# A change to a kernel

A Trainium2 kernel in raw Bass. Each change is traced through the code before it is run; then its result is given, and at the end why.

## The inputs

From the reference program:

~~~python
kernel_name = 'mk_xattn_seq_d1_seqx_r2_5eebc4'
~~~

The reference program's inputs, by name, type and shape:

~~~text
x: float32 [2, 2048, 512]
ctx_768: float32 [2, 77, 384]
mask_BxS2_if1: int32 [2, 77]
L0_xattn_Wq: float32 [512, 4096]
L0_xattn_Wk: float32 [384, 4096]
L0_xattn_Wv: float32 [384, 4096]
L0_xattn_Wo: float32 [4096, 512]
L0_xattn_gamma: float32 [512]
L0_xattn_beta: float32 [512]
~~~

## The kernel

This version passes the check below. Parts that the changes do not touch are left out, as marked.

~~~python
from contextlib import ExitStack
import concourse.bass as bass
from concourse import mybir
F32 = mybir.dt.float32
F32R = mybir.dt.float32r
I32 = mybir.dt.int32
ALU = mybir.AluOpType
ACT = mybir.ActivationFunctionType
AX_X = mybir.AxisListType.X
P = 128
BANK = 512
EPS = 1e-5
DMA_INC = 16
HALF_LOWEST = -3.0e38
PAD_FROM = 96
STRIP = 32
# ... lines 17 to 20 left out
        self.model = self.model_t * P
        self.ctx_t = ctx_t.shape[1]
        self.toks = ctx_t.shape[2]
        self.batches, self.keys = mask.shape
        self.heads = w_proj.shape[0]
        self.dim = w_proj.shape[2] * P
        self.dim_t = self.dim // P
        self.row = self.heads * self.keys
        self.half = self.row // 2
# ... lines 30 to 35 left out
        self.rest = self.keys - self.main
        self.rest_toks = self.batches * self.rest
        self.rest_rows = self.heads * self.rest
        self.key_t = -(-self.row // P)
        self.per_batch = self.tiles // self.batches
# ... lines 41 to 44 left out
def build(nc, x_tiles, x_rows, ctx_t, wk, wq_t, wv, wo, mask, gamma, beta, out):
    s = Shapes(x_tiles, ctx_t, wk, wo, mask)
    T, H, USES = s.tiles, s.heads, 2 * s.heads
    W_RING, XT_RING, X_RING, OUT_RING = 3, 2, 3, 3
# ... lines 49 to 51 left out
    FREE_VW = 3
    FULL_PROJ, FULL_OUT = 3, 2
    RESTS_OF_VECTOR = (USES - 1,)
    STRIPS = P // STRIP
    NPAIRS = T // 2
    A11, A12, A22, S1, S2, S3, S4 = range(7)
    T1, T2, T4, T3 = range(4)
    PRODUCTS, SPLITS, COMBINED = 7, 4, 5
    KT = s.model_t // 2
    T_ORDER = (T1, T3, T2, T4)
    T_STEPS = {T1: 3, T3: 5, T2: 6, T4: 8}
    T_PARTS = [(n, b) for b in range(s.batches) for n in T_ORDER]
    t_no = {part: n + 1 for n, part in enumerate(T_PARTS)}
    assert CHUNK == 2 and s.per_batch % 2 == 0
    with ExitStack() as stack:
        def sb(name, shape, dt=F32):
            return stack.enter_context(nc.sbuf_tensor(name, shape, dt))
        def sem(name):
            return stack.enter_context(nc.semaphore(name))
# ... lines 71 to 85 left out
        with ExitStack() as late:
            def lt(name, shape, dt=F32):
                return late.enter_context(nc.sbuf_tensor(name, shape, dt))
# ... lines 89 to 98 left out
        with ExitStack() as raw:
            w_proj_sb = [raw.enter_context(nc.sbuf_tensor(f"w_proj{n}", [P, s.dim_t, s.ctx_t, P], F32))
                         for n in range(W_RING)]
            w_out_sb = [raw.enter_context(nc.sbuf_tensor(f"w_out{n}", [P, s.model_t, s.dim_t, P], F32))
# ... lines 103 to 108 left out
        rest = [sb(f"rest{n}", [P, 2, s.toks]) for n in range(2)]
# ... lines 110 to 114 left out
        w_proj_hi, wo_lo_odd, t_sb = [], [], []
        def vw_and_proj(name, n):
            with ExitStack() as early:
                early.enter_context(nc.sbuf_tensor(f"vw_first{n}", [P, FREE_VW, s.batches, s.model], F32R))
                w_proj_hi.append(early.enter_context(nc.sbuf_tensor(f"w_proj_hi{n}", [P, s.dim_t, s.ctx_t, P], F32R)))
            with ExitStack() as early:
                early.enter_context(nc.sbuf_tensor(f"vw_taken{n}", [P, FREE_VW, s.batches, s.model], F32R))
                if n == 0:
                    t_sb.extend(early.enter_context(nc.sbuf_tensor(f"t_sb{b}", [P, KT, s.kept_half], F32))
                                for b in range(s.batches + 1))
                else:
                    wo_lo_odd.append(early.enter_context(nc.sbuf_tensor("wo_lo_odd", [P, s.model_t, s.dim_t, P], F32R)))
            return sb(name, [P, s.key_t, s.batches, s.model], F32R)
        vw_hi = vw_and_proj("vw_hi", 0)
        vw_lo = vw_and_proj("vw_lo", 1)
        with ExitStack() as spare:
            first_keys = spare.enter_context(nc.sbuf_tensor("first_keys", [P, s.dim_t, s.toks], F32))
        xt_in = [sb(f"xt_in{n}", [P, CHUNK, s.model]) for n in range(XT_RING)]
        t_hi0 = sb("t_hi0", [P, 3, KT, s.kept_half], F32R)
        sb("gap11", [P, 3 * KT * (s.half - s.kept_half)])
        t_lo0 = sb("t_lo0", [P, 3, KT, s.kept_half], F32R)
        sb("gap12", [P, 3 * KT * (s.half - s.kept_half)])
# ... lines 137 to 145 stand in the diff
        neg_max = [sb(f"neg_max{n}", [P, H]) for n in range(2)]
        sums = [sb(f"sums{n}", [P, H]) for n in range(2)]
        inv_sums = sb("inv_sums", [P, H])
        stats = sb("stats", [P, 1, 6])
# ... lines 150 to 152 left out
        with ExitStack() as early:
            def et(name, shape, dt=F32):
                return early.enter_context(nc.sbuf_tensor(name, shape, dt))
            w_out_hi = [et("w_out_hi0", [P, s.model_t, s.dim_t, P], F32R), w_out_hi1]
            with ExitStack() as parts:
                second_keys = parts.enter_context(nc.sbuf_tensor("second_keys", [P, s.kept_row], F32))
            wo_lo_late = et("wo_lo_late", [P, s.model_t, s.dim_t, P], F32R)
            v_rest = [et(f"v_rest{n}", [P, s.dim_t, STRIP]) for n in range(2)]
            ctx_turned = et("ctx_turned", [P, s.ctx_t, s.toks])
            rest_rows = et("rest_rows", [P, s.batches, s.model])
# ... lines 163 to 180 left out
        pairs = [stack.enter_context(nc.psum_tensor(f"pair{n}", [P, 2, 512], F32)) for n in range(4)]
# ... lines 182 to 190 left out
        HALF_HEADS = s.heads // 2
        slots_a = bank_a[:, 0:HALF_HEADS * s.slot].rearrange("p (h k) -> p h k", k=s.slot)
        scores_a, kept_a = slots_a[:, :, 0:s.keys], slots_a[:, :, 0:s.kept]
        ps_vw, ps_strips = pairs[2][:, 0, 0:s.model], pairs[2][:, 1, 0:P]
        sum_z, sum_w = pairs[1][:, :, 0:s.kept_half], pairs[3][:, :, 0:s.kept_half]
# ... lines 196 to 203 left out
        ld_rest = [sem(f"ld_rest{n}") for n in range(2)]
        stored = [sem(f"stored{n}") for n in range(OUT_RING)]
        stored_last = sem("stored_last")
        pe_proj, pe_outp = sem("pe_proj"), sem("pe_outp")
        pe_pt, pe_out = sem("pe_pt"), sem("pe_out")
        pe_last, pe_prod = sem("pe_last"), sem("pe_prod")
        act_ctx_hi, act_p_hi, act_o_hi = sem("act_ctx_hi"), sem("act_p_hi"), sem("act_o_hi")
        act_kv_hi, act_a_hi, act_strip, act_vw_hi = sem("act_kv_hi"), sem("act_a_hi"), sem("act_strip"), sem("act_vw_hi")
        act_exp, act_pt_hi = sem("act_exp"), sem("act_pt_hi")
        act_scaled, act_t_hi, act_xo_hi, act_s1 = sem("act_scaled"), sem("act_t_hi"), sem("act_xo_hi"), sem("act_s1")
        act_x = sem("act_x")
        act_exp_a, act_seed, pe_open = sem("act_exp_a"), sem("act_seed"), sem("pe_open")
        dve_mask, dve_ctx_lo, dve_o_lo = sem("dve_mask"), sem("dve_ctx_lo"), sem("dve_o_lo")
        dve_kv_lo, dve_rest = sem("dve_kv_lo"), sem("dve_rest")
        dve_a_lo, dve_vw_lo = sem("dve_a_lo"), sem("dve_vw_lo")
        dve_max, dve_inv, dve_prob = sem("dve_max"), sem("dve_inv"), sem("dve_prob")
        dve_pt_lo, dve_resid, dve_stats, dve_mv = sem("dve_pt_lo"), sem("dve_resid"), sem("dve_stats"), sem("dve_mv")
        dve_ve, dve_rows, dve_t, dve_t_lo = sem("dve_ve"), sem("dve_rows"), sem("dve_t"), sem("dve_t_lo")
        dve_comb, dve_half_max = sem("dve_comb"), sem("dve_half_max")
        dve_rel, dve_first_keys, dve_last_key = sem("dve_rel"), sem("dve_first_keys"), sem("dve_last_key")
        dve_centred, dve_pad, dve_last = sem("dve_centred"), sem("dve_pad"), sem("dve_last")
# ... lines 225 to 227 left out
        pool_o_lo, pool_v_rest, pool_turned = sem("pool_o_lo"), sem("pool_v_rest"), sem("pool_turned")
# ... lines 229 to 237 left out
        def first(pair, u):
# ... lines 239 to 265 left out
        def half_cols(w, half):
            return w[:, 2 * half:2 * half + 2, :, :]
# ... lines 268 to 280 left out
        def split_before(u):
            return sum(not whole_out(v) for v in range(u))
        def rests_before(u, of_vector):
            return 2 * sum(not whole_out(v) and by_vector(v) == of_vector for v in range(u))
        def by_vector(u):
            return u < H or u in RESTS_OF_VECTOR
        def values(u, k, low):
            at = low * s.toks + s.rest
# ... lines 289 to 296 left out
        def place(h, b):
            return h ^ b
        def values_lo(u):
            return wo_lo_even if (u - H) % 2 == 0 else wo_lo_odd[0] if u < H + 5 else wo_lo_late
# ... lines 301 to 313 left out
            return nth_product(p, 4 if p < 2 else 5)
        def use_w_out(u):
            return use(u - (W_RING if u % W_RING == 0 else 0), W_RING)
# ... lines 317 to 323 stand in the diff
                    (y, hi[1][1], lo[1][1], ALU.add), (w, y, z, ALU.subtract),
# ... lines 325 to 331 stand in the diff
            return range(T_STEPS[T_ORDER[at - 1]] if at else 0, T_STEPS[n])
        def t_done(n, b):
            ahead = [part for part in T_PARTS if t_no[part] <= t_no[n, b]]
            return sum(len(steps_of(m)) for m, _ in ahead)
        def batch_of(p):
            return 2 * p // s.per_batch
        kv_scale = [float(s.dim) ** -0.5] * H + [1.0] * H
        block = stack.enter_context(nc.Block())
        @block.sync
        def _(sp):
            xt_v = x_tiles.rearrange("t p k q -> p t (k q)")
            x_v = x_rows.rearrange("(t p) n -> p t n", p=P)
            def load_xt(c):
                if c < XT_RING:
                    sp.wait_ge(dve_first_keys, 2)
                else:
                    sp.wait_ge(act_xo_hi, SPLITS * (c - XT_RING + 1))
                    sp.wait_ge(pool_sum, 4 * (c - XT_RING + 1))
                    sp.wait_ge(pool_xo_lo, SPLITS * (c - XT_RING + 1))
                sp.dma_start(xt_in[c % XT_RING][:, :, :], xt_v[:, CHUNK * c:CHUNK * (c + 1), :])\
                  .then_inc(ld_xt[c % XT_RING], DMA_INC)
            def load_x(c):
                if c >= X_RING:
                    sp.wait_ge(dve_resid, CHUNK * (c - X_RING + 1))
                sp.dma_start(x_in[c % X_RING][:, :, :], x_v[:, CHUNK * c:CHUNK * (c + 1), :])\
                  .then_inc(ld_x[c % X_RING], DMA_INC)
            def load_w_proj(u):
                src = (wk, wv)[u // H][u % H]
                if u >= W_RING:
                    sp.wait_ge(pe_proj, 2 * (u - W_RING + 1))
                if u == 0:
                    for m in range(1, s.dim_t, 2):
                        sp.dma_start(tile_cols(w_proj_sb[0], m), tile_cols(src, m)).then_inc(ld_first[m], DMA_INC)
                elif u == 1:
                    for m in range(1, s.dim_t, 2):
                        sp.dma_start(tile_cols(w_proj_sb[1], m), tile_cols(src, m)).then_inc(ld_second[m], DMA_INC)
                else:
                    sp.dma_start(w_proj_sb[u % W_RING][:, :, :, :], src).then_inc(ld_w_proj[u % W_RING], DMA_INC)
            def load_w_out(u):
                src = (wq_t, wo)[u // H][u % H]
                if u >= W_RING:
                    sp.wait_ge(pe_outp, 2 * (u - W_RING + 1))
                if u == 0:
                    for half in range(2):
                        sp.dma_start(half_cols(w_out_sb[0], half), half_cols(src, half)).then_inc(ld_third[half], DMA_INC)
                else:
# ... lines 378 to 389 stand in the diff
                if u + 1 < USES:
                    load_w_proj(u + 1)
                if u == 1:
                    sp.wait_ge(pe_proj, 1)
                load_w_out(u)
                if u >= H + W_RING:
                    move_strips(u - H - W_RING)
                if u == H:
                    sp.dma_start(gamma_sb[:, :], gamma.partition_broadcast(P)).then_inc(ld_gamma, DMA_INC)
                    sp.dma_start(beta_sb[:, :], beta.partition_broadcast(P)).then_inc(ld_beta, DMA_INC)
                if H + 2 <= u < H + 2 + XT_RING:
                    load_xt(u - H - 2)
            for h in range(H - W_RING, H):
                move_strips(h)
            sp.wait_ge(pe_outp, 2 * USES)
            for c in range(X_RING):
                load_x(c)
            for i in range(T + OUT_RING):
# ... lines 408 to 412 left out
                if t == LAST:
                    sp.wait_ge(dve_last, 2)
                    sp.dma_start(out[t * P:(t + 1) * P, 0:COLS], out_sb[t % OUT_RING][:, 0:COLS])\
                      .then_inc(stored[t % OUT_RING], DMA_INC)
                elif t >= 0:
                    sp.wait_ge(pool_out, t + 1)
                    if t == LAST - 1:
                        sp.wait_ge(dve_last, 1)
                    sp.dma_start(out[t * P:(t + 1) * P, :], out_sb[t % OUT_RING][:, :])\
                      .then_inc(stored[t % OUT_RING], DMA_INC)
            for n in range(OUT_RING):
                sp.wait_ge(stored[n], DMA_INC * len(range(n, T, OUT_RING)))
            sp.wait_ge(stored_last, DMA_INC)
        @block.tensor
        def _(pe):
# ... lines 428 to 472 left out
            def out_product_full(u):
# ... lines 474 to 477 left out
                for m in range(s.model_t):
                    half = m // 2
                    if u == 0 and m % 2 == 0:
                        pe.wait_ge(ld_third[half], DMA_INC)
                    elif m == 0:
                        pe.wait_ge(ld_w_out[u % W_RING], use_w_out(u))
                    if u > 0 and m % 2 == 0:
                        pe.wait_ge(dve_a_lo, 2 * (u - 1) + half + 1)
# ... lines 486 to 488 left out
            def out_product(u):
                wait_kv(u, 1)
                for m in range(s.model_t):
                    half = m // 2
                    if m % 2 == 0:
                        pe.wait_ge(act_o_hi, 2 * split_before(u) + half + 1)
                        pe.wait_ge(dve_o_lo, rests_before(u, True) + half + 1)
                        pe.wait_ge(dve_a_lo, 2 * (u - 1) + half + 1)
                    mm = short_product(ps_outp[half], m % 2, w_out_hi[u % 2], w_out_lo[u % W_RING],
                                       kv_split(u), m, s.dim_t)
                    if m % 2:
                        mm.then_inc(pe_outp, 1)
            def value_product(u):
                h = u - H
                hi, lo = wide(w_out_hi[u % 2]), wide(values_lo(u))
                wait_kv(u, 1)
                if h == 0:
                    pe.wait_ge(dve_a_lo, 2 * H)
                else:
                    pe.wait_ge(dve_vw_lo, 2 * h)
# ... lines 509 to 516 stand in the diff
                                       stop=(k == s.dim_t - 1 and n == len(passes) - 1))
                mm.then_inc(pe_outp, 1)
            def value_strips(u):
                h, w = u - H, wide(w_out_sb[u % W_RING])
                pe.wait_ge(pool_v_rest, h + 1)
                pe.wait_ge(ld_w_out[u % W_RING], use_w_out(u))
                if h == 0:
                    pe.wait_ge(dve_a_lo, 2 * H)
                else:
                    pe.wait_ge(act_strip, h)
                for k in range(s.dim_t):
                    for g in range(STRIPS):
                        mm = pe.matmul(ps_strips[g * STRIP:(g + 1) * STRIP, :], v_rest[u % 2][:, k, :],
                                       w[:, k, g * P:(g + 1) * P], start=(k == 0), stop=(k == s.dim_t - 1))
# ... lines 531 to 541 left out
            def open_bank_a():
                taken = HALF_HEADS * s.slot
                pe.wait_ge(act_t_hi, len(T_PARTS))
                pe.wait_ge(dve_t_lo, len(T_PARTS))
# ... lines 546 to 569 left out
            def last_products(p):
# ... lines 571 to 575 left out
                product(p, kept_heads(bank_b[:, 0:s.kept_half]), A22, t_at(t_hi, a_hi, T4, b), t_at(t_lo, a_lo, T4, b), False)
            def transpose_prob(i):
# ... lines 578 to 580 left out
                else:
                    pe.wait_ge(dve_vw_lo, 2 * H)
                    pe.wait_ge(act_strip, H)
                for j in range(s.key_t - 1):
                    pe.transpose(ps_pt[:, j // 4, (j % 4) * P:(j % 4 + 1) * P], mains_of(prob[i % 2][:, :])[:, j, :],
                                 identity[:, :])
                j = s.key_t - 1
                mm = pe.transpose(ps_pt[0:s.rest_rows, j // 4, (j % 4) * P:(j % 4 + 1) * P],
                                  prob_rest[i % 2][:, :], identity[:, :])
# ... lines 590 to 595 stand in the diff
                hi, lo = pt_hi[i % 2], pt_lo[i % 2]
                passes = [(hi, vw_hi), (hi, vw_lo), (lo, vw_hi)]
                for j in range(s.key_t):
                    for n, (ps, v) in enumerate(passes):
                        mm = pe.matmul(ps_out[:, i % 2, 0:s.model], ps[:, j, :], v[:, j, b, :],
                                       start=(j == 0 and n == 0),
                                       stop=(j == s.key_t - 1 and n == len(passes) - 1))
                mm.then_inc(pe_out, 1)
            def last_out_rows():
                b = LAST // s.per_batch
# ... lines 606 to 608 left out
                passes = [(hi, vw_hi), (hi, vw_lo), (lo, vw_hi)]
# ... lines 610 to 618 left out
            pe.wait_ge(ld_ctx, DMA_INC)
            project_full(0)
            for u in range(USES):
# ... lines 622 to 631 left out
                elif u < USES - 1:
# ... lines 633 to 641 left out
            product_s3(0)
            last_products(0)
            first_products(1)
            product_on_a(1)
# ... lines 646 to 652 stand in the diff
                a = 2 * p
                first_products(p)
                transpose_prob(a - 2)
                out_rows(a - 3)
# ... lines 657 to 667 left out
        def _(act):
            for w, ld, to in ((wk[0], ld_first, w_proj_sb[0]), (wk[1], ld_second, w_proj_sb[1])):
                for m in range(0, s.dim_t, 2):
                    act.dma_start(tile_cols(to, m), tile_cols(w, m)).then_inc(ld[m], DMA_INC)
            act.dma_start(mask_sb[:, :], mask.rearrange("b k -> (b k)").partition_broadcast(P)).then_inc(ld_mask, DMA_INC)
            def round_rel():
                act.wait_ge(dve_rel, 1)
                act.activation(rel_split[:, :, 0:s.kept_toks], ctx_rel[:, :, :], ACT.Copy).then_inc(act_ctx_hi, 1)
            def round_w_proj(u):
                act.wait_ge(ld_w_proj[u % W_RING], use_w_proj(u))
                if u >= FULL_PROJ + 2:
                    act.wait_ge(pe_proj, 2 * (u - 1))
                for half in range(2):
                    act.activation(half_cols(w_proj_hi[u % 2], half), half_cols(w_proj_sb[u % W_RING], half),
                                   ACT.Copy).then_inc(act_p_hi, 1)
            def round_w_out(u):
                act.wait_ge(ld_w_out[u % W_RING], use_w_out(u))
                if u > FULL_OUT:
                    act.wait_ge(pe_outp, 2 * (u - 1))
                for half in range(2):
                    act.activation(half_cols(w_out_hi[u % 2], half), half_cols(w_out_sb[u % W_RING], half),
                                   ACT.Copy).then_inc(act_o_hi, 1)
            def round_kv(u):
                if u >= 2:
                    act.wait_ge(pe_outp, 2 * (u - 1))
                to = first_keys if u == 0 else kv_full[u] if whole_out(u) else kv_split(u)
                toks = s.toks if u == 0 else toks_of(u)
                for half in range(2):
                    act.wait_ge(pe_proj, 2 * u + half + 1)
                    act.activation(to[:, 2 * half:2 * half + 2, 0:toks], whole_proj(u, half),
                                   ACT.Copy, scale=kv_scale[u]).then_inc(act_kv_hi, 1)
            def take_out_product(u, half):
                act.wait_ge(pe_outp, 2 * u + half + 1)
                act.activation(head_cols(a_hi, half, u), by_batch(first(ps_outp[half], u)), ACT.Copy).then_inc(act_a_hi, 1)
            def split_vw(h):
                act.wait_ge(pe_outp, main_done(h))
# ... lines 704 to 725 stand in the diff
                    act.wait_ge(dve_rows, s.batches)
                else:
                    act.wait_ge(act_exp_a, p)
                act.activation(scores_a, mask_bias[:, batch_of(p), :].rearrange("p (h k) -> p h k", k=s.keys),
                               ACT.Copy).then_inc(act_seed, 1)
            def exps_first(p):
                i = 2 * p
                act.wait_ge(dve_half_max, p + 1)
                for h in range(H):
# ... lines 735 to 739 left out
                    at = h % HALF_HEADS * s.keys
# ... lines 741 to 752 left out
            def round_t(n, b):
                act.wait_ge(dve_t, t_done(n, b))
                act.activation(t_at(t_hi, a_hi, n, b), t_sum(n, b), ACT.Copy).then_inc(act_t_hi, 1)
            def round_blocks(p):
                c = p
                act.wait_ge(ld_xt[c % XT_RING], use(c, XT_RING))
                if p >= 2:
                    act.wait_ge(pe_prod, PRODUCTS * (p - 1))
                elif p == 1:
                    act.wait_ge(pe_outp, 2 * (USES - 2))
                else:
                    act.wait_ge(pe_proj, 2 * (USES - 1))
                act.activation(xo_hi[p % 2][:, A11:A12 + 1, :, :],
                               xt_in[c % XT_RING][:, 0, :].rearrange("p (b k q) -> p b k q", b=2, q=P),
                               ACT.Copy).then_inc(act_xo_hi, 1)
                act.activation(xo_hi[p % 2][:, A22, :, :], block_of(c, 1, 1), ACT.Copy).then_inc(act_xo_hi, 1)
            def round_sums(p):
                act.wait_ge(pool_sum, 4 * p + 2)
                act.activation(xo_hi[p % 2][:, S1:S2 + 1, :, :], x_sum[:, 0:2, :, :], ACT.Copy).then_inc(act_xo_hi, 1)
                act.wait_ge(pool_sum, 4 * p + 4)
                act.activation(xo_hi[p % 2][:, S3:S4 + 1, :, :], x_sum[:, 2:4, :, :], ACT.Copy).then_inc(act_xo_hi, 1)
            def copy_s1(p):
# ... lines 775 to 777 left out
                act.activation(kept_heads(s1[:, :]), kept_a, ACT.Copy).then_inc(act_s1, 1)
            def split_pt(i):
# ... lines 780 to 782 left out
                act.activation(pt_hi[i % 2][:, :, :], pt_blocks, ACT.Copy).then_inc(act_pt_hi, 1)
            def scale(i):
# ... lines 785 to 787 left out
                act.activation(c, c, ACT.Copy, scale=rstd[i % 2][:, 0:1]).then_inc(act_scaled, 1)
            def scale_first_half(i):
# ... lines 790 to 792 left out
                act.activation(c, c, ACT.Copy, scale=rstd[i % 2][:, 0:1]).then_inc(act_scaled, 1)
            def last_x():
# ... lines 795 to 798 left out
                act.activation(last_ab, halves_of(x_in[c % X_RING][:, LAST % CHUNK, :]), ACT.Copy).then_inc(act_x, 1)
            round_rel()
            round_kv(0)
            for u in range(USES):
                if u + 1 < USES and u >= H:
                    round_w_out(u + 1)
                if u + 1 < USES:
# ... lines 806 to 836 stand in the diff
            exps_second(0)
            split_pt(0)
            round_blocks(2)
# ... lines 840 to 845 stand in the diff
                copy_s1(p)
                split_pt(a - 2)
                if p > 2:
                    scale(a - 4)
                if p + 1 < NPAIRS:
                    round_blocks(p + 1)
                    round_sums(p + 1)
# ... lines 853 to 865 left out
            act.dma_start(out[LAST * P:T * P, COLS:s.model], out_sb[LAST % OUT_RING][:, COLS:s.model])\
               .then_inc(stored_last, DMA_INC)
        @block.vector
        def _(dve):
            def relate_ctx():
                dve.wait_ge(ld_ctx, DMA_INC)
# ... lines 872 to 877 left out
            def split_rel():
                dve.wait_ge(act_ctx_hi, 1)
                dve.tensor_tensor(rel_split[:, :, s.kept_toks:2 * s.kept_toks], ctx_rel[:, :, :],
                                  rel_split[:, :, 0:s.kept_toks].bitcast(F32), ALU.subtract).then_inc(dve_ctx_lo, 1)
# ... lines 882 to 893 left out
            def split_w_out(u):
                to = w_out_lo[u % W_RING] if u < H else values_lo(u)
                for half in range(2):
                    dve.wait_ge(act_o_hi, 2 * split_before(u) + half + 1)
                    dve.tensor_tensor(half_cols(to, half), half_cols(w_out_sb[u % W_RING], half),
                                      half_cols(w_out_hi[u % 2], half).bitcast(F32), ALU.subtract)\
                       .then_inc(dve_o_lo, 1)
# ... lines 901 to 904 left out
            def split_kv(u):
                for half in range(2):
# ... lines 907 to 909 left out
                    if whole(u):
                        dve.scalar_tensor_tensor(out=tiles[:, :, toks:2 * toks], in0=whole_proj(u, half),
                                                 scalar=kv_scale[u], in1=tiles[:, :, 0:toks].bitcast(F32),
                                                 op0=ALU.mult, op1=ALU.subtract).then_inc(dve_kv_lo, 1)
                        continue
                    r = next_rest()[:, :, 0:toks]
                    dve.scalar_tensor_tensor(out=r, in0=first(ps_proj[half], u), scalar=kv_scale[u],
                                             in1=tiles[:, :, 0:toks].bitcast(F32), op0=ALU.mult,
                                             op1=ALU.subtract).then_inc(dve_rest, 1)
# ... lines 919 to 922 left out
            def take_out_product(u, half):
                pair = ps_outp[half]
                if u < FULL_OUT:
                    dve.wait_ge(act_a_hi, 2 * u + half + 1)
                    dve.tensor_tensor(head_cols(a_lo, half, u), by_batch(first(pair, u)),
                                      head_cols(a_hi, half, u).bitcast(F32), ALU.subtract).then_inc(dve_a_lo, 1)
                else:
                    r = by_batch(next_rest()[:, :, 0:s.kept_toks])
                    dve.wait_ge(act_a_hi, 2 * u + half + 1)
                    dve.tensor_tensor(r, by_batch(first(pair, u)), head_cols(a_hi, half, u).bitcast(F32), ALU.subtract)\
                       .then_inc(dve_rest, 1)
                    dve.wait_ge(dve_rest, rests[0])
                    dve.tensor_tensor(head_cols(a_lo, half, u), by_batch(second(pair, u)), r, ALU.add)\
                       .then_inc(dve_a_lo, 1)
            def split_vw(h):
                for n in range(2):
                    dve.wait_ge(act_vw_hi, 2 * h + n + 1)
                    dve.tensor_tensor(vw_half(vw_lo, h, n), ps_vw[n * s.main:(n + 1) * s.main, :],
                                      vw_half(vw_hi, h, n).bitcast(F32), ALU.subtract).then_inc(dve_vw_lo, 1)
            def split_rest(b):
                dve.wait_ge(act_vw_hi, 2 * H + b + 1)
                dve.tensor_tensor(vw_lo[0:s.rest_rows, s.key_t - 1, b, :], rest_rows[0:s.rest_rows, b, :],
                                  vw_hi[0:s.rest_rows, s.key_t - 1, b, :].bitcast(F32), ALU.subtract)\
                   .then_inc(dve_vw_lo, 1)
            def clear_pad(v):
                dve.wait_ge(pe_proj, 2 * H)
                dve.memset(v[PAD_FROM:P, s.key_t - 1, :, :].bitcast(F32), 0.0).then_inc(dve_pad, 1)
            def bias_rows():
                dve.wait_ge(dve_mask, 1)
                for b in range(s.batches):
# ... lines 953 to 972 stand in the diff
                                  t_at(t_hi, a_hi, n, b).bitcast(F32), ALU.subtract).then_inc(dve_t_lo, 1)
            def combine_first(p):
                add_u2(p)
# ... lines 976 to 988 left out
            def last_key_bias(p, heads):
                at = batch_of(p) * s.keys + s.kept
# ... lines 991 to 1001 left out
            def max_of(to, src):
                return dve.tensor_reduce(to, src, AX_X, ALU.max, negate=True)
# ... lines 1004 to 1008 left out
                if p > 0:
                    dve.wait_ge(act_exp, a - 1)
                max_of(neg_max[a % 2][:, 0:HALF_HEADS], scores_a).then_inc(dve_half_max, 1)
# ... lines 1012 to 1017 stand in the diff
                dve.tensor_tensor(kept_of(c12[:, :]), kept_heads(bank_d[:, 0:s.kept_half]), kept_heads(w2), ALU.add)\
                   .then_inc(dve_comb, 1)
                dve.wait_ge(dve_comb, COMBINED * p + 4)
# ... lines 1021 to 1045 left out
            def split_pt(i):
                dve.wait_ge(act_pt_hi, i + 1)
                dve.tensor_tensor(pt_lo[i % 2][:, :, :], pt_blocks, pt_hi[i % 2][:, :, :].bitcast(F32),
                                  ALU.subtract).then_inc(dve_pt_lo, 1)
            def residual(i):
# ... lines 1051 to 1054 left out
                if i == 0:
                    dve.wait_ge(ld_gamma, DMA_INC)
# ... lines 1057 to 1059 left out
            def layer_norm(i):
                moments(i)
                centre(i, ps_out[:, i % 2, 0:s.model])
            def moments(i):
                y = ps_out[:, i % 2, 0:s.model]
# ... lines 1065 to 1070 left out
            def add_eps(i):
                mv = mean_var[i % 2]
                dve.wait_ge(dve_mv, i + 1)
                if i >= 2:
                    dve.wait_ge(pool_rstd, i - 1)
                dve.tensor_scalar(var_eps[i % 2][:, :], mv[:, 1:2], EPS, None, ALU.add).then_inc(dve_ve, 1)
            def centre(i, y):
                mv = mean_var[i % 2]
                if i >= 2:
                    dve.wait_ge(pool_out, i - 1)
                dve.scalar_tensor_tensor(out=centred[i % 2][:, :], in0=y, scalar=mv[:, 0:1], in1=gamma_sb[:, :],
                                         op0=ALU.subtract, op1=ALU.mult).then_inc(dve_centred, 1)
            def finish(i, cols):
                last = i % OUT_RING
                dve.wait_ge(pool_rstd, i + 1)
                dve.wait_ge(dve_centred, i + 1)
                dve.wait_ge(stored[last], DMA_INC * (i // OUT_RING))
                dve.scalar_tensor_tensor(out=out_sb[last][:, cols], in0=centred[i % 2][:, cols],
# ... lines 1089 to 1093 left out
            def last_centre():
# ... lines 1095 to 1099 left out
                dve.scalar_tensor_tensor(out=halves_of(centred[LAST % 2][:, :]), in0=last_ab, scalar=mv[:, 0:1],
                                         in1=halves_of(gamma_sb[:, :]), op0=ALU.subtract, op1=ALU.mult)\
                   .then_inc(dve_centred, 1)
            relate_ctx()
            split_rel()
# ... lines 1105 to 1110 stand in the diff
                    take_out_product(u, 0)
                    if not whole_out(u + 1) and by_vector(u + 1):
# ... lines 1113 to 1151 stand in the diff
            combine_c22(1)
            split_pt(0)
            normalise(1)
            combine_c12(1)
# ... lines 1156 to 1159 left out
            moments(0)
            for p in range(2, NPAIRS):
                a = 2 * p
                if p == 2:
                    normalise(a - 1)
                    combine_first(p)
                    split_pt(a - 2)
                    centre(0, ps_out[:, 0, 0:s.model])
                else:
                    combine_first(p)
                    normalise(a - 1)
                    split_pt(a - 2)
                residual(a - 3)
                moments(a - 3)
                combine_c22(p)
                max_c11(p)
                centre(a - 3, ps_out[:, (a - 3) % 2, 0:s.model])
# ... lines 1177 to 1179 left out
                normalise(a)
                residual(a - 2)
                moments(a - 2)
                if p == NPAIRS - 1:
# ... lines 1184 to 1189 stand in the diff
            residual(T - 2)
            layer_norm(T - 2)
            last_moments(0)
            finish(LAST - 1, slice(COLS, s.model))
# ... lines 1194 to 1196 left out
            finish(LAST, slice(COLS, s.model))
        @block.gpsimd
        def _(pool):
# ... lines 1200 to 1210 left out
            def shift(i):
                pool.wait_ge(act_scaled, i + 1)
                if i >= OUT_RING:
                    pool.wait_ge(stored[i % OUT_RING], DMA_INC * (i // OUT_RING))
                pool.tensor_tensor(out_sb[i % OUT_RING][:, :], centred[i % 2][:, :], beta_sb[:, :], ALU.add)\
                    .then_inc(pool_out, 1)
            def shift_first_half(i):
                pool.wait_ge(act_scaled, i + 1)
                pool.wait_ge(stored[i % OUT_RING], DMA_INC * (i // OUT_RING))
                pool.tensor_tensor(out_sb[i % OUT_RING][:, 0:COLS], centred[i % 2][:, 0:COLS], beta_sb[:, 0:COLS],
                                   ALU.add).then_inc(pool_out, 1)
            def block_sums(p):
# ... lines 1223 to 1234 left out
                pool.tensor_tensor(sum2, sum1, a11, ALU.subtract).then_inc(pool_sum, 1)
                pool.tensor_tensor(sum3, a11, a21, ALU.subtract).then_inc(pool_sum, 1)
                pool.wait_ge(pool_sum, 4 * p + 2)
                pool.tensor_tensor(sum4, a12, sum2, ALU.subtract).then_inc(pool_sum, 1)
            def split_block(p, block, count, rounded):
# ... lines 1240 to 1242 left out
                elif p == 1:
                    pool.wait_ge(pe_outp, 2 * USES)
                else:
                    pool.wait_ge(pe_proj, 2 * USES)
# ... lines 1247 to 1250 left out
                pool.tensor_tensor(xo_lo[p % 2][:, blocks, :, :], src, xo_hi[p % 2][:, blocks, :, :].bitcast(F32),
                                   ALU.subtract).then_inc(pool_xo_lo, 1)
            def split_sums(p, block, rounded):
                pool.wait_ge(act_xo_hi, SPLITS * p + rounded)
                blocks, at = slice(block, block + 2), block - S1
                pool.tensor_tensor(xo_lo[p % 2][:, blocks, :, :], x_sum[:, at:at + 2, :, :],
                                   xo_hi[p % 2][:, blocks, :, :].bitcast(F32), ALU.subtract).then_inc(pool_xo_lo, 1)
            for v in v_rest:
                pool.memset(v[:, :, s.rest_toks:STRIP], 0.0)
            pool.wait_ge(ld_ctx, DMA_INC)
            for b in range(s.batches):
                pool.tensor_copy(ctx_turned[:, :, (1 - b) * s.keys:(2 - b) * s.keys],
                                 ctx_sb[:, :, b * s.keys:(b + 1) * s.keys]).then_inc(pool_turned, 1)
            for u in (v for v in range(USES) if not whole(v)):
                for half in range(2):
                    pool.wait_ge(act_p_hi, 2 * rounded_before(u) + half + 1)
                    pool.tensor_tensor(half_cols(w_proj_lo[u % W_RING], half), half_cols(w_proj_sb[u % W_RING], half),
                                       half_cols(w_proj_hi[u % 2], half).bitcast(F32), ALU.subtract)\
# ... lines 1269 to 1278 stand in the diff
                    pool.wait_ge(pe_outp, 2 * (u - 1))
                pool.tensor_tensor(v_rest[u % 2][:, :, 0:s.rest_toks].rearrange("p m (n k) -> p m n k", n=2),
                                   rest_values(u, 0), rest_values(u, 1), ALU.add)\
                    .then_inc(pool_v_rest, 1)
                if u == USES - 2:
# ... lines 1284 to 1288 left out
            pool.wait_ge(ld_beta, DMA_INC)
# ... lines 1290 to 1313 left out
def kernel(x, ctx_768, mask_BxS2_if1, L0_xattn_Wq, L0_xattn_Wk, L0_xattn_Wv, L0_xattn_Wo, L0_xattn_gamma,
# ... lines 1315 to 1318 left out
    batches, queries, model = x.shape
# ... lines 1320 to 1352 left out
~~~

## The check

Each version is built for the chip and then run in the instruction-level simulator with its race detector on. The run must end, and the outputs must be finite and agree with the reference within bounds. A version can fail by a data race, a semaphore race, a deadlock, NaN or inf, wrong values, a read of memory that it has not written, or a refusal by the build. The simulator fills memory that was never written with NaN and refuses most reads of bytes that still belong to an earlier tile.

## Change 1, to the kernel above

~~~diff
--- before.py
+++ after.py
@@ -137,9 +137,9 @@
         t_hi1 = sb("t_hi1", [P, 3, KT, s.kept_half], F32R)
         sb("gap13", [P, 3 * KT * (s.half - s.kept_half)])
         t_hi, t_lo = [t_hi0, t_hi1], [t_lo0, t_lo1]
+        with ExitStack() as early:
+            strip_sb = [early.enter_context(nc.sbuf_tensor(f"strip_sb{n}", [P, s.model], F32)) for n in range(2)]
         c12 = sb("c12", [P, s.half])
-        with ExitStack() as early:
-            strip_sb = [early.enter_context(nc.sbuf_tensor(f"strip_sb{n}", [P, P], F32)) for n in range(2)]
         prob_rest = [sb(f"prob_rest{n}", [P, s.rest_rows]) for n in range(2)]
         sb("gap2", [P, 288 - 2 * s.rest_rows])
         prob1 = sb("prob1", [P, s.row])
@@ -317,7 +317,7 @@
         def use_w_proj(u):
             return use(u - (W_RING if u % W_RING < 2 else 0), W_RING)
         def right_steps(b):
-            x, y, z, w = t_sb[b][:, :, :], t_sb[s.batches][:, :, :], sum_z, sum_w
+            x, y, z, w = t_sb[2 * b][:, :, :], t_sb[1][:, :, :], sum_z, sum_w
             hi = [[right(a_hi, b, half, cols).bitcast(F32) for cols in range(2)] for half in range(2)]
             lo = [[right(a_lo, b, half, cols).bitcast(F32) for cols in range(2)] for half in range(2)]
             return [(z, hi[0][1], lo[0][1], ALU.add), (w, z, hi[0][0], ALU.subtract), (x, w, lo[0][0], ALU.subtract),
@@ -325,7 +325,7 @@
                     (z, y, x, ALU.subtract),
                     (w, hi[1][0], z, ALU.subtract), (x, w, lo[1][0], ALU.add)]
         def t_sum(n, b):
-            return {T1: t_sb[b][:, :, :], T3: sum_w, T2: sum_z, T4: t_sb[b][:, :, :]}[n]
+            return {T1: t_sb[2 * b][:, :, :], T3: sum_w, T2: sum_z, T4: t_sb[2 * b][:, :, :]}[n]
         t_steps = [right_steps(b) for b in range(s.batches)]
         def steps_of(n):
             at = T_ORDER.index(n)
@@ -378,12 +378,11 @@
                     sp.dma_start(w_out_sb[u % W_RING][:, :, :, :], src).then_inc(ld_w_out[u % W_RING], DMA_INC)
             def move_strips(h):
                 sp.wait_ge(act_strip, h + 1)
-                for g in range(STRIPS):
-                    for n in range(s.batches):
-                        b = (h + n) % 2
-                        to, at = place(h, b) * s.rest, g * STRIP + n * s.rest
-                        sp.dma_start(rest_rows[to:to + s.rest, b, g * P:(g + 1) * P],
-                                     strip_sb[h % 2][at:at + s.rest, :]).then_inc(ld_rest[h % 2], DMA_INC)
+                for n in range(s.batches):
+                    b = (h + n) % 2
+                    to = place(h, b) * s.rest
+                    sp.dma_start(rest_rows[to:to + s.rest, b, :], strip_sb[h % 2][n * s.rest:(n + 1) * s.rest, :])\
+                      .then_inc(ld_rest[h % 2], DMA_INC)
             sp.dma_start(ctx_sb[:, :, :], ctx_t).then_inc(ld_ctx, DMA_INC)
             load_w_proj(0)
             for u in range(USES):
@@ -509,8 +508,10 @@
                 for k in range(s.dim_t):
                     if k % 2 == 0:
                         pe.wait_ge(act_o_hi, 2 * split_before(u) + k // 2 + 1)
-                        pe.wait_ge(dve_o_lo if by_vector(u) else pool_o_lo,
-                                   rests_before(u, by_vector(u)) + k // 2 + 1)
+                    if not by_vector(u):
+                        pe.wait_ge(pool_o_lo, 2 * rests_before(u, False) + k + 1)
+                    elif k % 2 == 0:
+                        pe.wait_ge(dve_o_lo, rests_before(u, True) + k // 2 + 1)
                     passes = [(0, hi), (0, lo), (1, hi)]
                     for n, (low, w) in enumerate(passes):
                         mm = pe.matmul(ps_vw, values(u, k, low), w[:, k, :], start=(k == 0 and n == 0),
@@ -590,6 +591,8 @@
                 mm.then_inc(pe_pt, 1)
             def out_rows(i):
                 b = i // s.per_batch
+                if i % s.per_batch == 0:
+                    pe.wait_ge(dve_vw_lo, 2 * H + b + 1)
                 pe.wait_ge(dve_pt_lo, i + 1)
                 if i >= 2:
                     pe.wait_ge(dve_centred, i - 1)
@@ -646,7 +649,6 @@
             transpose_prob(0)
             product_s3(1)
             last_products(1)
-            pe.wait_ge(dve_vw_lo, 2 * H + s.batches)
             out_rows(0)
             transpose_prob(1)
             for p in range(2, NPAIRS):
@@ -704,22 +706,26 @@
                 if h == 0:
                     act.wait_ge(pe_proj, 2 * H)
                 elif h // 2 == FREE_VW:
-                    act.wait_ge(dve_t_lo, len(T_PARTS))
+                    act.wait_ge(dve_t_lo, t_no[T4, 0])
+                    act.wait_ge(dve_t, t_done(T2, 1))
                 for n in range(2):
                     act.activation(vw_half(vw_hi, h, n), ps_vw[n * s.main:(n + 1) * s.main, :], ACT.Copy)\
                        .then_inc(act_vw_hi, 1)
             def take_strips(h):
                 act.wait_ge(pe_outp, strips_done(h))
                 if h >= 2:
-                    act.wait_ge(ld_rest[h % 2], DMA_INC * STRIPS * s.batches * (h // 2))
-                act.activation(strip_sb[h % 2][:, :], ps_strips, ACT.Copy).then_inc(act_strip, 1)
-            def split_rest():
-                for n in range(2):
-                    act.wait_ge(ld_rest[n], DMA_INC * STRIPS * s.batches * (H // 2))
-                act.wait_ge(dve_pad, 2)
-                for b in range(s.batches):
-                    act.activation(vw_hi[0:s.rest_rows, s.key_t - 1, b, :], rest_rows[0:s.rest_rows, b, :], ACT.Copy)\
-                       .then_inc(act_vw_hi, 1)
+                    act.wait_ge(ld_rest[h % 2], DMA_INC * s.batches * (h // 2))
+                for g in range(STRIPS):
+                    e = act.activation(strip_sb[h % 2][0:s.rest_toks, g * P:(g + 1) * P],
+                                       ps_strips[g * STRIP:g * STRIP + s.rest_toks, :], ACT.Copy)
+                e.then_inc(act_strip, 1)
+            def split_rest(b):
+                if b == 0:
+                    for n in range(2):
+                        act.wait_ge(ld_rest[n], DMA_INC * s.batches * (H // 2))
+                    act.wait_ge(dve_pad, 2)
+                act.activation(vw_hi[0:s.rest_rows, s.key_t - 1, b, :], rest_rows[0:s.rest_rows, b, :], ACT.Copy)\
+                   .then_inc(act_vw_hi, 1)
             def seed(p):
                 if p == 0:
                     act.wait_ge(pe_open, 1)
@@ -806,31 +812,41 @@
                     round_kv(u + 1)
                 if u + 2 < USES and not whole(u + 2):
                     round_w_proj(u + 2)
-                if H < u <= H + 4:
-                    b = (u - H - 1) // 2
-                    if (u - H) % 2:
-                        round_t(T3, b)
-                        round_t(T2, b)
-                if u == USES - 2:
-                    round_blocks(0)
-                    round_sums(0)
                 if u < H:
                     take_out_product(u, 0)
                     if not whole_out(u + 1):
                         round_w_out(u + 1)
                     take_out_product(u, 1)
-                elif u < USES - 1:
-                    split_vw(u - H)
-                    take_strips(u - H)
-                    if u < H + 4:
-                        round_t(T4 if (u - H) % 2 else T1, (u - H) // 2)
-                else:
+                    continue
+                if u == H + 1:
+                    round_t(T3, 0)
+                elif u == H + 4:
+                    round_t(T3, 1)
+                elif u == USES - 3:
+                    round_blocks(0)
+                elif u == USES - 2:
+                    round_sums(0)
+                elif u == USES - 1:
                     seed(0)
                     take_strips(u - H)
                     round_blocks(1)
-                    split_vw(u - H)
+                split_vw(u - H)
+                if u < USES - 1:
+                    take_strips(u - H)
+                if u == H:
+                    round_t(T1, 0)
+                elif u == H + 1:
+                    round_t(T2, 0)
+                elif u == H + 2:
+                    round_t(T4, 0)
+                elif u == H + 3:
+                    round_t(T1, 1)
+                elif u == H + 4:
+                    round_t(T2, 1)
+                elif u == H + 5:
+                    round_t(T4, 1)
             copy_s1(0)
-            split_rest()
+            split_rest(0)
             round_sums(1)
             exps_first(0)
             copy_s1(1)
@@ -840,6 +856,7 @@
             round_sums(2)
             exps_first(1)
             split_pt(1)
+            split_rest(1)
             exps_second(1)
             for p in range(2, NPAIRS):
                 a = 2 * p
@@ -953,20 +970,18 @@
                     low = mask_low[:, b * s.keys:(b + 1) * s.keys].unsqueeze(1).to_broadcast([P, H // 2, s.keys])
                     dve.tensor_tensor(mask_bias[:, b, :].rearrange("p (h k) -> p h k", h=H // 2), low, low, ALU.add)\
                        .then_inc(dve_rows, 1)
-            def right_sum(n, b):
-                if n == T1:
-                    dve.wait_ge(dve_a_lo, 2 * H)
-                if n == T1 and b > 0:
-                    dve.wait_ge(dve_t_lo, t_no[T2, b - 1])
-                elif n == T4:
-                    dve.wait_ge(dve_t_lo, t_no[T2, b])
-                done = t_done(n, b) - len(steps_of(n))
-                for k in steps_of(n):
+            def right_sum(b, first, last):
+                for k in range(first, last):
+                    if k == 0:
+                        dve.wait_ge(dve_a_lo, 2 * H)
+                    if k == 0 and b > 0:
+                        dve.wait_ge(dve_t_lo, t_no[T2, b - 1])
+                    elif k == T_STEPS[T2]:
+                        dve.wait_ge(dve_t_lo, t_no[T2, b])
+                    if b or k:
+                        dve.wait_ge(dve_t, b * T_STEPS[T4] + k)
                     to, x, y, op = t_steps[b][k]
-                    if done:
-                        dve.wait_ge(dve_t, done)
                     dve.tensor_tensor(to, x, y, op).then_inc(dve_t, 1)
-                    done += 1
             def split_t(n, b):
                 dve.wait_ge(act_t_hi, t_no[n, b])
                 dve.tensor_tensor(t_at(t_lo, a_lo, n, b), t_sum(n, b),
@@ -1012,6 +1027,8 @@
             def combine_c12(p):
                 a = 2 * p
                 dve.wait_ge(pe_prod, PRODUCTS * p + 6)
+                if p == 0:
+                    dve.wait_ge(ld_rest[0], DMA_INC * s.batches * (H // 2))
                 if new_batch(p):
                     low = last_key_bias(p, HALF_HEADS)
                     dve.tensor_tensor(last_of(c12[:, :]), low, low, ALU.add).then_inc(dve_last_key, 1)
@@ -1105,6 +1122,8 @@
             relate_first_keys()
             bias_of_mask()
             for u in range(USES):
+                if H <= u < USES - 1 and by_vector(u + 1):
+                    split_w_out(u + 1)
                 if u + 1 < USES and not whole_out(u + 1):
                     split_kv(u + 1)
                 if u < H:
@@ -1113,39 +1132,46 @@
                         split_w_out(u + 1)
                     take_out_product(u, 1)
                     continue
-                if u == H + 4:
+                if u == H:
+                    right_sum(0, 0, 3)
+                elif u == H + 1:
+                    right_sum(0, 5, 6)
+                    split_t(T1, 0)
+                    split_t(T3, 0)
+                elif u == H + 2:
+                    split_t(T2, 0)
+                    right_sum(0, 6, 8)
+                elif u == H + 3:
+                    split_t(T4, 0)
+                    right_sum(1, 2, 4)
+                elif u == H + 4:
+                    right_sum(1, 5, 6)
+                    split_t(T1, 1)
+                elif u == H + 5:
+                    split_t(T2, 1)
+                    right_sum(1, 6, 8)
+                elif u == H + 6:
                     split_t(T4, 1)
-                elif u < H + 4:
-                    b = (u - H) // 2
-                    if (u - H) % 2:
-                        split_t(T1, b)
-                        split_t(T3, b)
-                        split_t(T2, b)
-                    else:
-                        if b:
-                            split_t(T4, b - 1)
-                        right_sum(T1, b)
-                if u + 1 < USES and by_vector(u + 1):
-                    split_w_out(u + 1)
                 split_vw(u - H)
-                if u < H + 4:
-                    if (u - H) % 2:
-                        right_sum(T4, b)
-                    else:
-                        right_sum(T3, b)
-                        right_sum(T2, b)
+                if u == H:
+                    right_sum(0, 3, 5)
+                elif u == H + 2:
+                    right_sum(1, 0, 2)
+                elif u == H + 3:
+                    right_sum(1, 4, 5)
                 elif u == H + 4:
+                    split_t(T3, 1)
+                elif u == H + 5:
+                    clear_pad(vw_lo)
                     bias_rows()
-                elif u == H + 5:
+                elif u == H + 6:
                     clear_pad(vw_hi)
-                    clear_pad(vw_lo)
             combine_first(0)
             max_c11(0)
             combine_c22(0)
             combine_c12(0)
             combine_c21(0)
-            for b in range(s.batches):
-                split_rest(b)
+            split_rest(0)
             normalise(0)
             combine_first(1)
             max_c11(1)
@@ -1184,6 +1210,8 @@
                     normalise(a + 1)
                     split_pt(a)
                 centre(a - 2, ps_out[:, (a - 2) % 2, 0:s.model])
+                if p == 2:
+                    split_rest(1)
             residual(T - 3)
             layer_norm(T - 3)
             split_pt(T - 1)
@@ -1269,10 +1297,11 @@
                         .then_inc(pool_p_lo, 1)
             for u in range(H, USES):
                 if not by_vector(u):
-                    for half in range(2):
-                        pool.wait_ge(act_o_hi, 2 * split_before(u) + half + 1)
-                        pool.tensor_tensor(half_cols(values_lo(u), half), half_cols(w_out_sb[u % W_RING], half),
-                                           half_cols(w_out_hi[u % 2], half).bitcast(F32), ALU.subtract)\
+                    for k in range(s.dim_t):
+                        if k % 2 == 0:
+                            pool.wait_ge(act_o_hi, 2 * split_before(u) + k // 2 + 1)
+                        pool.tensor_tensor(values_lo(u)[:, k, :, :], w_out_sb[u % W_RING][:, k, :, :],
+                                           w_out_hi[u % 2][:, k, :, :].bitcast(F32), ALU.subtract)\
                             .then_inc(pool_o_lo, 1)
                 pool.wait_ge(dve_kv_lo, 2 * split_before(u) + 2)
                 if u >= H + 2:
~~~

### Trace

1. The diff, hunk by hunk.
   - `strip_sb` moves ahead of `c12` and widens to `[P, s.model]`.
   - `right_steps` and `t_sum` use `t_sb[2 * b]` as x and `t_sb[1]` as y.
   - `move_strips`: 2 DMAs per head instead of 8.
   - `value_product`: waits on `pool_o_lo` per k.
   - `out_rows`: waits on `dve_vw_lo` at each batch start; the single wait before `out_rows(0)` goes.
   - ACT: `split_vw` waits, `take_strips` in four copies, `split_rest(b)`, a new `round_t` order, an earlier `round_blocks(0)`, a later `split_rest(1)`.
   - DVE: `right_sum` by step range, a wait in `combine_c12`, an earlier `split_w_out`, new placement of `split_t`, `clear_pad`, `bias_rows` and `split_rest(1)`.
   - Pool: four subtractions per use instead of two.

2. Shapes. The branches `H+4` then `USES-3` fit H=8, USES=16. STRIP 32, PAD_FROM 96 and the five-tile pattern fit keys=77, main=64, rest=13: `rest_toks`=26, `rest_rows`=104, `key_t`=5, half=308, kept_half=304. Model 512 and dim 512 give four tiles each. These are inferred.

3. Does the wider strip pair hit a live buffer? It takes 4096 bytes from the start of `c12`. `c12` is 0..1232, `prob_rest` 1248..2080, the gap runs to 2400, `prob1` 2400..4864. So `strip_sb[0]` (0..2048) lies on `c12` and `prob_rest`; `strip_sb[1]` (2048..4096) on the end of `prob_rest`, the gap and `prob1`. `neg_max` at 4864 is not reached. `combine_c12(0)` now waits `ld_rest[0]` ≥ 16·2·4 = 128. Heads 0, 2, 4, 6 post 32 each, so 128 is the full count. The exps that fill `prob1` follow `split_rest(0)` on ACT, which waits for both `ld_rest`. An earlier alias of `prob1` would be in lines left out; none is printed.

4. Strip contents. Before, group g sat at partitions 32g and all 128 were copied. Now rows 32g..32g+26 go to partitions 0..26, columns 128g..128g+128. The DMA takes rows 13n..13n+13 to `rest_rows` at `(h^b)*13`, all 512 columns. Same mapping. PSUM input at partitions 0/32/64/96 with an SBUF output at 0 is a per-operand start. Only the fourth copy increments `act_strip`; the Trainium skill's PSUM page calls the ScalarE queue strict FIFO with engine-attached updates at completion, so the earlier three are covered.

5. Ring waits. `take_strips(2)` waits 32, from move 0, which sync issues at u=11 after `load_w_out(11)` needs `pe_outp` 18. PE reaches that with use 8. `take_strips(7)` waits `ld_rest[1]` ≥ 96 from heads 1, 3, 5; move 5 follows the sync loop, whose last load needs only `pe_outp` 26. No cycle.

6. T sums. The steps are 0-2 (T1), 3-4 (T3), 5 (T2), 6-7 (T4). DVE issues 0-2, 3-4 at H; 5 at H+1; 6-7 at H+2; then batch 1: 0-1 at H+2, 2-3 and 4 at H+3, 5 at H+4, 6-7 at H+5. That is every step once, in order, each waiting `dve_t` ≥ 8b+k. ACT order: T1,T3,T2,T4 at H, H+1, H+1, H+2; then H+3, H+4, H+4, H+5. DVE splits follow the same order, so `t_no` counts match.

7. Overwrites in the T sums. Step 0 of batch 1 writes `sum_z`; it waits `dve_t_lo` ≥ 3, after T2,0 is split, hence rounded. Step 6 writes `sum_w` after T2 of its batch, so T3 has been taken. Step 7 rewrites x after T1 was split. While ACT rounds T3 from pair 3, DVE's step 5 touches pair 1; while ACT rounds T2 from pair 1, `split_t(T3)` reads pair 3. No shared bank.

8. Is there a cycle between ACT and DVE? ACT `round_t(T3,0)` at H+1 needs `dve_t` 5, made at the end of DVE's H after `split_vw(0)`, which ACT finished. DVE's `split_t(T3,0)` at H+1 needs that rounding, before either engine's `split_vw(1)`. `round_t(T3,1)` needs 13, made at the end of H+3. `round_t(T4,1)` needs 16, made at H+5. All resolve.

9. `t_sb` under `vw_hi`. One key tile is 4096 bytes; `t_sb[0]` is 12288..14720, `[1]` 14720..17152, `[2]` 17152..19584. Tile 3 (12288..16384) touches only `[0]` and `[1]`. `split_vw(6)` waits `dve_t_lo` ≥ 4 (last of `[0]`) and `dve_t` ≥ 14 (step 5, last read of y). Exact. `t_sb[2]` reaches only into tile 4: its pad is cleared at H+6, after `split_t(T4,1)` on the same engine, and `split_rest(0)` waits `dve_pad` 2, with `seed(0)` behind `pe_open` as well.

10. `wo_lo_odd` under `vw_lo` tiles 3 and 4 is last read by use H+3; `clear_pad(vw_lo)` at H+5 follows `split_vw(5)`, which implies later PE work is done. Fine.

11. Pool counts. `rests_before` already returns 2 per use; doubled it is 4, plus k+1. Four increments per use match. Pool's k=0,1 wait for half 0 and k=2,3 for half 1. `w[:, k]` is the same dimension as `half_cols`. USES-1 stays on `dve_o_lo`.

12. `split_w_out(15)` moves ahead of `split_kv(15)`. It waits `act_o_hi` from `round_w_out(15)`, first in ACT's u=14 and behind `pe_outp` 28, so use 13's read of `wo_lo_late` is over. No cycle.

13. `round_blocks(0)` at H+5 formerly followed `round_kv(15)`, which implied `pe_proj` 32; now only 30 is assured. Its own wait is `2 * (USES - 1)` = 30. If `xo_hi[0]` lay on use 15's weights, this would race. The placement is left out; `xo_hi[1]` and Pool's low parts have different counts, which suggests each count was fitted to its region.

14. `split_rest(1)` moves late: ACT after `split_pt(1)`, DVE at the end of p=2. `rest_rows` must stay intact until then, but buffers over the early region are in lines 163 to 180, left out. Counts are right: `act_vw_hi` 17 then 18, `dve_vw_lo` 17 then 18; `out_rows(0)` waits 17, and the first tile of batch 1 waits 18. With several pairs per batch that is issued after DVE's p=2. The tile-4 slice of batch 1 is not read before.

15. Weighing. All visible counts, orders and overlays close. The riskiest new visible access is `c12` over `strip_sb[0]`, closed by `dve.wait_ge(ld_rest[0], DMA_INC * s.batches * (H // 2))`. The remaining doubt is the unseen placement over `rest_rows` and under `xo_hi[0]`, where a data race is possible. The forecast is that the version passes.

Verdict before the run: it passes the check (chance of passing: 73 in 100).

### Result

The version failed with a data race.

~~~text
RaceCondition: Single-core race (core 0)
WRITE(vw_hi) without proper synchronization with prior op READ(t_sb2) which is DVE instruction #125, but this WRITE is only synchronized with DVE instructions through #117.
Prior Instruction I-4129 : DVE TensorTensor wait:S[act_t_hi]>=8 out=[dt.float32r@t_lo1_set+1216:[[1824, 128], [1, 608]]] in=[dt.float32@t_sb2_set:[[608, 128], [1, 608]], dt.float32@t_hi1_set+1216:[[1824, 128], [1, 608]]] op=AluOpType.subtract  update:S[dve_t_lo]++1
Current Instruction I-4135 : DVE Memset wait:S[pe_proj]>=16 out=[dt.float32@vw_hi_set+495616:[[5120, 32], [1, 1024]]] mode=Const constant=0  update:S[dve_pad]++1
~~~

## Trying a fix

At `u == H + 6` the vector engine issues `split_t(T4, 1)` (I-4129), which reads `t_sb2`, then `clear_pad(vw_hi)` (I-4135). The memset starts at 495616 = 96 * 5120 + 4096, so it covers elements 4096 to 5119 of partitions 96 to 127. `t_sb2` holds elements 4288 to 4895 there. `pe_proj` >= 16 does not count that read, and `split_vw(6)` between them rests on ACT waits for `dve_t_lo` 4 and `dve_t` 14. Step 9 relied on engine order, which is no completion. The change relaxed the ACT wait from `len(T_PARTS)` and moved `split_t(T4, 1)` to this turn. A repair can supply `dve_t_lo` 8 before this memset. Restoring 8 in ACT's `split_vw` would delay tile 3, which does not touch `t_sb2`. `clear_pad(vw_lo)` does not cover `t_sb2`.

~~~diff
--- before.py
+++ after.py
@@ -1166,4 +1166,5 @@
                     bias_rows()
                 elif u == H + 6:
+                    dve.wait_ge(dve_t_lo, len(T_PARTS))
                     clear_pad(vw_hi)
             combine_first(0)
~~~

The eighth `dve_t_lo` increment belongs to `split_t(T4, 1)`, so the memset starts only after that read. It is issued earlier in the same turn and needs nothing from the memset, so no cycle arises. ACT's `split_rest(0)` is covered through `dve_pad` 2. The remaining risk is a later fault that this one hid, chiefly the late `split_rest(1)` reading `rest_rows` under left-out placements; that weighs less than the closed fault. Chance of passing: 83 in 100.

The patched version failed with a data race.

~~~text
RaceCondition: Single-core race (core 0)
READ(rest_rows) without proper synchronization with prior op WRITE(centred0) which is DVE instruction #191, but this READ is only synchronized with DVE instructions through #189.
Prior Instruction I-4290 : DVE TensorScalarPtr wait:S[pool_out]>=1 out=[dt.float32@centred0_set:[[512, 128], [1, 512]]] in=[dt.float32@pair3_set:[[1024, 128], [1, 512]], dt.float32@mean_var0_set:[[2, 128], [1, 1]], dt.float32@gamma_sb_set:[[512, 128], [1, 512]]] op0=AluOpType.subtract reverse0=False op1=AluOpType.mult reverse1=False apply_transpose=False is_tensor_scalar_addr=False is_scalar_tensor_tensor=True is_tensor_tensor_scan=False negate_second_output=False  update:S[dve_centred]++1
[cut]
~~~

### A second try, on top of the first

The first fault is gone, and one that it hid now shows. The message is cut before the reader of `rest_rows`; it is likely the vector engine's `split_rest(1)`, placed straight after `centre(a - 2, ...)` at `p == 2`. The write I-4290, DVE #191, waits `pool_out` >= 1, which is `i - 1` for `i = 2`, so it is that `centre(2)`. Thus `centred0` lies on bytes of `rest_rows` still to be read, and the earlier `centre(0, ...)` has already overwritten them. A wait after #191 would only order a read of lost data. The read must precede `centre(0, ...)` and complete first. After `moments(0)` it can: `act_vw_hi` 18 needs only ACT's `exps_first(1)` and `split_pt(1)`. A wait for `dve_vw_lo` 18 then guards every later write.

~~~diff
--- before.py
+++ after.py
@@ -1186,4 +1186,6 @@
             split_pt(1)
             moments(0)
+            split_rest(1)
+            dve.wait_ge(dve_vw_lo, 2 * H + s.batches)
             for p in range(2, NPAIRS):
                 a = 2 * p
@@ -1212,6 +1214,4 @@
                     split_pt(a)
                 centre(a - 2, ps_out[:, (a - 2) % 2, 0:s.model])
-                if p == 2:
-                    split_rest(1)
             residual(T - 3)
             layer_norm(T - 3)
~~~

Both `centre(0, ...)` and `centre(2)` now follow the completed read, and ACT's read is ordered before them through `act_vw_hi` 18. The counts stay 17 then 18. ACT reaches its `split_rest(1)` with work the vector engine has issued before `moments(0)`, so a cycle is unlikely. The risk is another buffer in left-out lines that covers `rest_rows` and is written before this point; this looks less likely than a pass. Chance of passing: 80 in 100.

The patched version passed the check.

The run confirms that the patched version passes; it was not run on a chip. For the check the patch cures both faults. Its second wait also holds `normalise(3)` and `combine_first(2)`; a wait just before `centre(0, ...)` could serve. "Needs only" is false: ACT also issues `exps_second(0)` and `round_blocks(2)` first. "Rests on ACT waits" omits PE's `dve_vw_lo` 12.

## Why change 1 failed

The first message supplies its own rule: a write must be synchronized with an earlier read even when both are on DVE. The strongest chain through `split_vw(6)` runs over `act_vw_hi` and `pe_outp` to PE's `pe.wait_ge(dve_vw_lo, 2 * h)`, which is 12 and ends at `split_vw(5)`. In the kernel before the change `split_t(T4, 1)` stood at `u == H + 4`, ahead of `split_vw(4)`, so PE's wait for 10 covered it, and `split_vw(5)` brought that back to DVE before the clear.

For this first pair a chip is probably not harmed. The Trainium skill calls the VectorE queue strict FIFO, and two DVE operations stand between the read and the memset (not run).

The second message is cut before its reader, and the placement of `centred0` over `rest_rows` is in lines left out. That the reader is DVE's `split_rest(1)` is therefore inferred; the pass after that call moved agrees with it. The second fault has another rule: where buffers share bytes, the last read of the old contents must complete before the first write of the new. Before the change both calls of `split_rest` on DVE stood ahead of `normalise(0)`, and so ahead of every `centre`.

On a chip. Only the checker objects to the first pair; by the code and the pages no harm to the result on a chip follows from it (not run).

The trace in hindsight. Step 9 went wrong. It found the overlap of `t_sb[2]` with tile 4, then closed it with "on the same engine", which took issue order for completion order. Its remark on `seed(0)` behind `pe_open` holds for ACT's write in `split_rest(0)`, because `open_bank_a` waits for `dve_t_lo` at `len(T_PARTS)` on PE. No wait of the memset leads there. The change moved the read two uses later and the clear of `vw_hi` only one.

Step 14 came close to the second fault. It said that `rest_rows` must stay intact until the late `split_rest(1)`, and it placed that call at the end of `p == 2`. It did not list the DVE writes that the call had been moved behind: `centre(0, ...)`, `centre(1)` and `centre(2)`. The placement is in lines left out, so the printed code raised the doubt, and the run settled it.

Step 15 ranked `c12` as the riskiest visible access. Its "All visible counts, orders and overlays close" is false for the memset. Its doubt about the placement over `rest_rows` was right, but the forecast still went for a pass.

To carry over. When a change moves a read later and an overlapping write stays on the same engine, follow the semaphore chain from the write back to that read's own increment, or to the increment of a later compute instruction of its engine, as PE's wait for 10 did before the change. Under this checker, program order on DVE did not close the pair. When a read moves behind writes, first ask whether one of them lies on its bytes: then a wait placed after that write cannot help, and the read has to complete ahead of the write or the two buffers must not share bytes.
